# A change to a kernel

A Trainium2 kernel in raw Bass. Each change is traced through the code before it is run; then its result is given, and at the end why.

## The inputs

From the reference program:

~~~python
kernel_name = 'mk_seq_postln_d2_jaxref_r8_5b15f9'
~~~

The reference program's inputs, by name, type and shape:

~~~text
L0_attn_x: float32 [1, 1024, 512]
L0_attn_w_attn: float32 [1536, 512]
L0_attn_w_proj: float32 [512, 512]
L0_attn_adapter_wte: float32 [10, 512]
L0_attn_gating: float32 [1]
L0_ffn_Wq: float32 [64, 512]
L0_ffn_Wr: float32 [48, 64]
L0_ffn_aux_keys: float32 [128, 64]
L0_ffn_aux_values: float32 [128, 512]
L0_ffn_Wvd: float32 [32, 512]
L0_ffn_Wvu: float32 [512, 32]
L0_ffn_Wu1: float32 [128, 512]
L0_ffn_bu1: float32 [128]
L0_ffn_Wu2: float32 [1, 128]
L0_ffn_bu2: float32 [1]
L0_ffn_gate_w1: float32 []
L0_ffn_gate_bias: float32 []
L0_ffn_log_rel: float32 [128]
L1_attn_Wq: float32 [512, 512]
L1_attn_Wk: float32 [512, 128]
L1_attn_Wv: float32 [512, 128]
L1_attn_Wo: float32 [512, 512]
L1_ffn_gate_w: float32 [1376, 512]
L1_ffn_up_w: float32 [1376, 512]
L1_ffn_down_w: float32 [512, 1376]
L1_ffn_gate_scale: float32 []
L1_ffn_up_scale: float32 []
L1_ffn_down_scale: float32 []
~~~

## The kernel

This version passes the check below. Parts that the changes do not touch are left out, as marked.

~~~python
from contextlib import ExitStack
import numpy as np
import concourse.bass as bass
from concourse import mybir
F32 = mybir.dt.float32
BF16 = mybir.dt.bfloat16
F32R = mybir.dt.float32r
ALU = mybir.AluOpType
ACT = mybir.ActivationFunctionType
AX = mybir.AxisListType.X
P = 128
T, C = 1024, 512
H, D = 32, 16
NT = T // P
KC = C // P
CH = T // 512
R = 4
# ... lines 18 to 26 stand in the diff
AW = HPT * ADP
BOT, RDIM, NSLOT, VB, HU = 64, 48, 128, 32, 128
INTER = 1376
NI = -(-INTER // P)
# ... lines 31 to 36 stand in the diff
M_TMP, M_WD, M_GH, M_RAW, M_WIN, M_GL = 49152, 61440, 83968, 129024, 137216, 153600
# ... lines 38 to 44 stand in the diff
        ap = ap.bitcast(dtype)
    if len(dims) > 1:
        names = "abcd"[:len(dims)]
        ap = ap.rearrange(f"p ({' '.join(names)}) -> p {' '.join(names)}",
                          **{k: int(v) for k, v in zip(names, dims)})
    return ap
class Chain:
    def __init__(self, engine, semaphore):
        self.engine, self.semaphore, self.count = engine, semaphore, 0
# ... lines 54 to 61 left out
def build(nc, d, out):
    with ExitStack() as stack:
        base = -(-nc.sbuf_base // 32) * 32
        stack.enter_context(nc.sbuf_tensor("fence", [P, MAP_END // 4], F32))
        def at(name, offset, shape, dtype=F32):
            return nc.alloc_sbuf_tensor_at(name, shape, dtype, offset=base + offset)
        x_tok = at("x_tok", M_X, [P, NT, C])
        xT = at("xT", M_XT, [P, KC, T])
        v_tok = at("v_tok", M_V, [P, NT, C])
        arena_o = at("arena_o", M_O, [P, 8192])
        arena_x = at("arena_x", M_XT, [P, 4096])
        arena_s = at("arena_s", M_S, [P, 12288])
        arena_p = at("arena_p", M_P, [P, 4096])
        v_grp = at("v_grp", M_VG, [P, 2, NT, R, VW])
        arena_w = at("arena_w", M_W, [P, 6144])
# ... lines 77 to 85 stand in the diff
                 enumerate((M_S + 20480, M_W + 4096))]
        x1_hl = [at("x1_h", M_XT, [P, KC, T], F32R), at("x1_l", M_S + 32768, [P, KC, T], F32R)]
        wo_hl = [[at(f"wo{n}_h", M_W + 16384, [P, KC, C], F32R),
                  at(f"wo{n}_l", M_F + 8192 * n, [P, KC, C], F32R)] for n in range(2)]
# ... lines 90 to 101 stand in the diff
        av_b = view(small, 1728, [KC, NSLOT])
        wvd_b = view(small, 3776, [KC, VB])
        wvu_b = view(small, 4288, [C], parts=VB)
# ... lines 105 to 110 left out
        ones = view(small, 8932, [P])
        eps = view(small, 9444, [1])
        ad = dict(
            a_rep=view(arena_f, 8192, [KC, AW]),
            ak_bd=view(arena_f, 9472, [KC, AW]),
            av_bd=view(arena_f, 10752, [KC, P], parts=AW),
            hm_k=view(arena_f, 12800, [HPT]),
            hm_v=view(arena_f, 12832, [HPT], parts=AW),
# ... lines 119 to 130 stand in the diff
                (wu2_b, d["f_wu2T"]), (bu1_b, d["f_bu1"]), (logrel_b, d["f_logrel"]),
                *[(scal[:, n:n + 1], d[k]) for n, k in enumerate(
                    ["f_bu2", "f_gate_w1", "f_gate_bias", "gating", "s_gate", "s_up", "s_down"])],
            ]))
        x_loaded = nc.alloc_semaphore("x_loaded")
# ... lines 136 to 142 stand in the diff
        lookup(nc, x_tok, xT, arena_o, arena_s, arena_p, w1_raw, w1_hl, x1_hl, ident, ones, eps, psum,
# ... lines 144 to 158 stand in the diff
class Phase:
    def __init__(self, nc, name, recycle=False):
        self.nc, self.name, self.stack, self.sems = nc, name, ExitStack(), []
        self.recycle = recycle
    def __enter__(self):
        return self
    def sem(self, name):
        self.sems.append(self.nc.alloc_semaphore(f"{self.name}_{name}"))
        return self.sems[-1]
# ... lines 168 to 174 left out
def products(pe, out, lhs, rhs, before=None):
# ... lines 176 to 181 left out
def load_and_project(nc, d, layer, m):
    nk = 4 if layer == 0 else 1
    n_out = C + nk * P + (C if layer == 0 else P)
    w = view(m["arena_w"], 0, [KC, n_out])
# ... lines 186 to 195 stand in the diff
    t_sin = view(m["arena_o"], 24576, [2, 512])
# ... lines 197 to 210 stand in the diff
    def batch_of(n):
        return next(b for b, (first, end) in enumerate(batches) if first <= n < end)
    def cut_of(piece):
        kind, k, n0 = piece
        return [a[:, k, n0:n0 + 512] for a in ((x_raw, xh, xl) if kind == "x" else (w, wh, wl))]
    n_units = len(units)
    ad = m["ad"] if layer == 0 else None
    def rotated(n):
        kind, t, c = units[n]
        return q_rot[:, t, 512 * c:512 * c + 512] if kind == "q" else k_rot[:, n % 2, :]
    with Phase(nc, f"proj{layer}") as ph:
        aux_loaded, tables = ph.sem("aux_loaded"), [ph.sem(f"tables{c}") for c in range(CH)]
# ... lines 223 to 230 stand in the diff
        arrived = [ph.sem(f"arrived{n}") for n in range(len(batches) if layer == 0 else 0)]
        cut_h, cut_l = ph.sem("cut_h"), ph.sem("cut_l")
        block = ph.block()
        @block.sync
        def _(sp):
            def load_tables(c):
                cs = slice(512 * c, 512 * c + 512)
                sp.dma_start(cos[:, cs], d[f"cos{layer}"][:, cs]).then_inc(tables[c], 16)
                sp.dma_start(sin[:, cs], d[f"sin{layer}"][:, cs]).then_inc(tables[c], 16)
            for n, (kind, k, n0) in enumerate(pieces):
                if n == 2 * KC:
                    sp.dma_start(rot, d["rot"]).then_inc(rot_loaded, 16)
# ... lines 243 to 246 left out
            if layer == 1:
                sp.dma_start(rot, d["rot"]).then_inc(rot_loaded, 16)
                load_tables(0)
            load_tables(1)
            if layer == 0:
# ... lines 252 to 256 left out
                for dst, src in ((m["ident"][:, :], d["ident"]),
                                 (view(m["arena_f"], 0, [KC, C]), d["wo0"].rearrange("(k p) n -> p k n", p=P)),
                                 *m["small_loads"]):
                    if len(dst.shape) == 3 and len(src.shape) == 2:
                        src = src.rearrange("p (k n) -> p k n", k=KC)
                    sp.dma_start(dst, src).then_inc(aux_loaded, 16)
# ... lines 263 to 287 stand in the diff
            def rotate(n):
                pe.wait_ge(raw_ready, n + 1)
# ... lines 290 to 293 left out
                pe.matmul(psum[:, 2 + n % 2, :], rot, raw[:, n % 2, :], start=True, stop=True)\
                    .then_inc(rot_ready, 1)
            for n, (kind, t, c) in enumerate(units):
# ... lines 297 to 303 stand in the diff
                         [lambda k, a=a: a[:, k, 512 * c:512 * c + 512] for a in (xh, xl)],
                         (lambda k: pe.wait_ge(cut_l, 2 * k + 2)) if layer == 0 and n == 0 else None)\
# ... lines 306 to 309 left out
            if layer == 0:
                pe.wait_ge(ad_loaded, 48)
                pe.wait_ge(cut_l, len(pieces))
# ... lines 313 to 334 left out
        def _(act):
            def high(n):
                act.wait_ge(sum_ready, n + 1)
                if n >= 2:
                    act.wait_ge(stored[n % 2], 16 * NPART * (n // 2))
                act.copy(parts[:, n % 2, 0, :], rotated(n)).then_inc(hi_ready, 1)
            def cut_high(n):
                first, end = batches[batch_of(n)]
                act.wait_ge(arrived[batch_of(n)], 16 * (end - first))
# ... lines 344 to 362 left out
            for c in range(CH if layer == 1 else 0):
                act.wait_ge(v_ready, CH + c + 1)
                act.copy(v_tok[:, 4 * c:4 * c + 4, 0:P],
                         psum[:, 6 + c, :].rearrange("p (t f) -> p t f", f=P)).then_inc(v_copied, 1)
# ... lines 367 to 376 stand in the diff
                raw_piece, h, lo = cut_of(pieces[n])
                dve.tensor_tensor(lo, raw_piece, h.bitcast(F32), ALU.subtract).then_inc(cut_l, 1)
            for n in range(min(len(pieces), 2 * KC)):
                cut_low(n)
            for n, (kind, t, c) in enumerate(units):
                if c not in [u[2] for u in units[:n]]:
                    dve.wait_ge(tables[c], 32)
                if 2 * KC + 2 * n < len(pieces):
                    cut_low(2 * KC + 2 * n)
# ... lines 386 to 395 stand in the diff
                    low(n - 1)
            low(n_units - 1)
            if layer == 0:
                dve.wait_ge(ad_loaded, 48)
                dve.wait_ge(ad_ready, 1)
                dve.tensor_tensor(
# ... lines 402 to 405 left out
                    .broadcast_to([P, KC, HPT, ADP]), ALU.mult).then_inc(ad_spread, 1)
                dve.tensor_tensor(
# ... lines 408 to 410 left out
                    .broadcast_to([AW, KC, HPT, D]), ALU.mult).then_inc(ad_spread, 1)
                dve.wait_ge(ad_spread, 2)
        @block.gpsimd
        def _(pool):
            if layer == 0:
# ... lines 416 to 453 stand in the diff
    HT = NT // 2
    prob = [view(arena_o, 16384 + 5120 * n, [HT, H * ADP]) for n in range(2)]
    pT = view(arena_o, 16384 + 10240, [2, KC, P], parts=AW)
    mx, y_ad = ad["mx"], ad["y"]
# ... lines 458 to 466 left out
    def heads(a):
        return a.rearrange("p t (h a) -> p t h a", a=ADP)
    with Phase(nc, "adapter") as ph:
        wo_cut = ph.sem("wo_cut")
        scores_ready, shifted, exped, prob_ready = (ph.sem(n) for n in
# ... lines 472 to 486 left out
        def _(pe):
            for what, n in order:
                if what == "scores":
# ... lines 490 to 496 left out
                    last.then_inc(scores_ready, 1)
                    continue
                if what == "y":
                    pe.wait_ge(turn_taken, turns.index(("T", n)) + 1)
# ... lines 501 to 510 left out
                bank = 4 + turn % 2
# ... lines 512 to 522 left out
        def _(act):
            for what, n in order:
# ... lines 525 to 527 left out
                if what in "VT":
                    turn = turns.index((what, n))
                    bank = 4 + turn % 2
                    act.wait_ge(turn_ready, turn + 1)
                    if what == "V":
                        act.copy(v_tok[:, n, :], psum[:, bank, :]).then_inc(turn_taken, 1)
# ... lines 534 to 538 left out
                if what == "V" and n in (0, 2):
                    half = n // 2
                    act.wait_ge(shifted, half + 1)
# ... lines 542 to 544 left out
        def _(dve):
            link = Chain(dve, chain_s)
            for half in range(2):
                dve.wait_ge(scores_ready, half + 1)
                if half:
                    dve.wait_ge(prob_ready, half)
# ... lines 551 to 554 left out
                dve.tensor_tensor(prob_h, ps, mx.rearrange("p t (h o) -> p t h o", o=1)
                                  .broadcast_to(wide), ALU.subtract).then_inc(shifted, 1)
                dve.wait_ge(exped, half + 1)
                dve.wait_ge(shifted, half + 1)
# ... lines 559 to 561 left out
                dve.tensor_tensor(prob_h, prob_h, mx.rearrange("p t (h o) -> p t h o", o=1)
                                  .broadcast_to(wide), ALU.mult).then_inc(prob_ready, 1)
def cut_weights(pool, cut, raw, hl):
    for k in range(KC):
        pool.tensor_copy(hl[0][:, k, :], raw[:, k, :]).then_inc(cut, 1)
        pool.wait_ge(cut, 2 * k + 1)
# ... lines 568 to 628 stand in the diff
    def turn_entry(u):
        return first_entry[u + 1] + lists[u + 1].index("T")
    blocks = [(u, kt) for u, (c, _) in enumerate(steps) for kt in range(n_tiles[c])]
    def first_column(c, kt):
# ... lines 633 to 643 stand in the diff
        block = ph.block()
        @block.sync
        def _(sp):
# ... lines 647 to 667 stand in the diff
                if number >= len(RING):
                    pe.wait_ge(qk_taken, number - len(RING) + 1)
                bank = RING[number % len(RING)]
# ... lines 671 to 712 stand in the diff
                n = first_exp[u] + 2 * kt
                o = first_column(c, kt)
                if kt >= 4 * c:
                    pe.wait_ge(masked, 8 * u + 2 * (kt - 4 * c) + 2)
# ... lines 717 to 758 left out
        def _(act):
            def exp(u, b):
                n = first_exp[u] + b
                o = first_column(steps[u][0], b // 2)
                act.wait_ge(scores_ready, n + 1)
# ... lines 764 to 768 left out
            def copy_o(u):
                c, g = steps[u]
                act.wait_ge(pv_done, first_exp[u + 1])
# ... lines 772 to 779 left out
        def _(dve):
            def join_max(u):
                dve.wait_ge(qk_taken, first_entry[u] + len(lists[u]))
                dve.tensor_tensor(mx[:, u % 2, 0, :], mx[:, u % 2, 0, :], mx[:, u % 2, 1, :], ALU.max)\
                    .then_inc(max_joined, 1)
            for b in range(NU + 1):
                if b == NU:
                    join_max(b - 1)
                for n, what in enumerate(lists[b]):
# ... lines 789 to 791 left out
                    bank = RING[number % len(RING)]
                    dve.wait_ge(qk_ready, number + 1)
# ... lines 794 to 801 stand in the diff
                        dve.wait_ge(max_ready, b - 1)
# ... lines 803 to 809 stand in the diff
        def _(pool):
            def load_v(u):
                n = n_tiles[steps[u][0]]
# ... lines 813 to 825 stand in the diff
                    pool.wait_ge(qk_taken, first_entry[u] + len(lists[u]))
                if u >= 2:
# ... lines 828 to 834 stand in the diff
                split_max(u)
            for u, (c, g) in enumerate(steps):
                for b in range(8 * c, 8 * c + 8):
                    n = first_exp[u] + b
# ... lines 839 to 841 left out
                    pool.affine_select(out=tri, in_=tri, compare_op=ALU.is_ge, fill=0.0, base=0,
                                       pattern=[[0, 2], [1, P]], channel_multiplier=-1).then_inc(masked, 1)
# ... lines 844 to 854 left out
def finish_attention(nc, layer, d, x_loaded, x_tok, xT, y_ad, arena_o, arena_s, w_next, wo_next,
# ... lines 856 to 861 left out
    with Phase(nc, f"fin{layer}") as ph:
# ... lines 863 to 925 left out
        def _(act):
            for s in range(NT + 4):
# ... lines 928 to 934 left out
                if 0 <= s - 2 < NT:
                    t = s - 2
                    act.wait_ge(var_ready, t + 1)
                    norm_root(act, stats[:, t % 2, :], eps).then_inc(dev_ready, 1)
# ... lines 939 to 998 left out
def lookup(nc, x_tok, xT, arena_o, arena_s, arena_p, w_raw, w_hl, x_hl, ident, ones, eps, psum,
# ... lines 1000 to 1005 left out
    at = view(arena_o, 16384, [NT, NSLOT])
# ... lines 1007 to 1022 left out
    with Phase(nc, "lookup") as ph:
# ... lines 1024 to 1050 left out
        def _(pe):
# ... lines 1052 to 1068 left out
            pe.matmul(psum[:, 6, 0:1], ones, lvs, start=True, stop=True).then_inc(mean_ready, 1)
# ... lines 1070 to 1111 left out
        def _(act):
# ... lines 1113 to 1137 left out
            for s in range(NT + 3):
# ... lines 1139 to 1145 left out
                if 1 <= s <= NT:
                    t = s - 1
                    act.wait_ge(row_var, t + 1)
                    norm_root(act, stats2[:, t % 2, :], eps).then_inc(dev_ready, 1)
                if s >= 3:
# ... lines 1151 to 1156 left out
                    act.copy(x_hl[0][:, :, P * t:P * t + P], src).then_inc(xT_copied, 1)
        @block.vector
        def _(dve):
# ... lines 1160 to 1194 left out
            dve.tensor_tensor(rest, at, mxs.rearrange("p (t o) -> p t o", o=1)
                              .broadcast_to([P, NT, NSLOT]), ALU.subtract).then_inc(shifted, 1)
# ... lines 1197 to 1226 left out
class SwigluArrays:
    def __init__(self, nc, at):
        self.nc = nc
        self.raw = at("ff_raw", M_RAW, [P, 2, 2 * KC * P])
        self.w_hl = [at(f"ff_w{n}", M_WIN + 8192 * n, [P, 2, 2 * KC * P], F32R) for n in range(2)]
        self.g_hl = [at(f"ff_g{n}", m, [P, NI, T], F32R) for n, m in enumerate((M_GH, M_GL))]
        self.wd_raw = at("ff_wd_raw", M_WD, [P, NI, C])
        self.wd_hl = [at(f"ff_wd{n}", M_XT + NI * C * 4 * n, [P, NI, C], F32R) for n in range(2)]
        self.silu = at("ff_silu", M_TMP, [P, 2, 512])
        self.h = at("ff_h", M_ROWS, [P, 2, C])
        self.prod = at("ff_prod", M_TMP + 4096, [P, 2, 512])
        self.stats = at("ff_stats", M_ROWS + 4096, [P, 2, 9])
        self.w_high, self.w_low = nc.alloc_semaphore("ff_w_high"), nc.alloc_semaphore("ff_w_low")
        self.arrived = [nc.alloc_semaphore(f"ff_arrived{n}") for n in range(2)]
        self.wd_arrived = nc.alloc_semaphore("ff_wd_arrived")
        self.in_weighed = nc.alloc_semaphore("ff_in_weighed")
        self.low_in = at("ff_low_in", M_ROWS + 4224, [P, NI])
        self.low_out = at("ff_low_out", M_ROWS + 4288, [P, NI])
        self.low_all = at("ff_low_all", M_ROWS + 4352, [P, 1])
        self.flags = at("ff_flags", M_ROWS + 4384, [1, NI + 1])
        self.probe = at("ff_probe", M_TMP + 8192, [P, 512], F32R)
        self.probe_low = [at(f"ff_probe_low{n}", m, [P, 512])
                          for n, m in enumerate((M_TMP + 10240, M_ROWS + 4608))]
# ... lines 1250 to 1254 left out
    def cut_high(self, engine, copy, i):
        engine.wait_ge(self.arrived[i % 2], 16 * (i // 2 + 1))
        copy(self.w_hl[0][:, i % 2, :], self.raw[:, i % 2, :]).then_inc(self.w_high, 1)
# ... lines 1258 to 1275 left out
def swiglu(nc, d, x_tok, x_hl, ff, s_gate, s_up, s_down, ones, eps, psum, out):
    rows = [min(P, INTER - P * i) for i in range(NI)]
    with Phase(nc, "swiglu") as ph:
        chain_s, stored = ph.sem("chain"), ph.sem("stored")
# ... lines 1280 to 1302 left out
        def _(pe):
# ... lines 1304 to 1314 left out
            for i in range(NI):
# ... lines 1316 to 1318 left out
                for c in range(CH):
# ... lines 1320 to 1322 left out
                    def products(a, b, ks):
                        for u in range(2):
                            for k in ks:
                                col = P * (KC * u + k)
# ... lines 1327 to 1366 left out
        def _(act):
            def high(n):
# ... lines 1369 to 1376 left out
            def weigh_out(k):
# ... lines 1378 to 1380 left out
                low = ff.probe_low[k % 2][0:rows[k], :]
# ... lines 1382 to 1467 left out
def _constants():
    cos0, sin0 = _rope(10000.0)
    cos1, sin1 = _rope(500000.0)
    rot = np.zeros((P, P), np.float32)
# ... lines 1472 to 1479 left out
def kernel(**inputs):
# ... lines 1481 to 1484 left out
    col = lambda v: np.broadcast_to(np.asarray(v).reshape(1, -1), (P, np.asarray(v).size)).copy()
# ... lines 1486 to 1507 left out
    for name, v in d.items():
        v = np.ascontiguousarray(v)
        arrays[f"in_{name}"] = v
        aps[name] = nc.dram_tensor(f"in_{name}", v.shape, mybir.dt.from_np(v.dtype),
                                   kind="ExternalInput").ap()
# ... lines 1513 to 1516 left out
~~~

## The check

Each version is built for the chip and then run in the instruction-level simulator with its race detector on. The run must end, and the outputs must be finite and agree with the reference within bounds. A version can fail by a data race, a semaphore race, a deadlock, NaN or inf, wrong values, a read of memory that it has not written, or a refusal by the build. The simulator fills memory that was never written with NaN and refuses most reads of bytes that still belong to an earlier tile.

## Change 1, to the kernel above

~~~diff
--- before.py
+++ after.py
@@ -18,9 +18,9 @@
 NG = H // R
 KV1 = 8
 NPART = 3
-KS = NPART * D
-KM = KS + 2
-NS = 4
+PAIRS = [(0, 0), (1, 0), (2, 0), (0, 1), (1, 1), (0, 2)]
+KS = len(PAIRS) * D
+KM = KS + NPART
 VW = 32
 ADP = 10
 HPT = P // D
@@ -31,6 +31,7 @@
 EPS = 1e-5
 BIG = 1e30
 NP_RING = 8
+NS = 4
 M_X, M_XT, M_V, M_O, M_S = 0, 16384, 32768, 49152, 81920
 M_P, M_VG, M_W, M_F, M_SMALL, M_ID = 131072, 147456, 155648, 180224, 196608, 207040
 MAP_END = 208064
@@ -38,7 +39,7 @@
 M_ROWS = 198656
 def view(arena, offset, dims, dtype=F32, parts=P):
     n = int(np.prod(dims))
-    size = 2 if dtype == BF16 else 4
+    size = 4 if dtype == F32 else 2
     assert offset % 4 == 0 and (n * size) % 4 == 0
     ap = arena[0:parts, offset // 4:offset // 4 + n * size // 4]
     if dtype != F32:
@@ -77,9 +78,8 @@
         arena_f = at("arena_f", M_F, [P, 4096])
         small = at("small", M_SMALL, [P, 2600])
         ident = at("ident", M_ID, [P, P])
-        pick = at("pick", M_ID + 512, [P, P], F32R)
-        pick_high = at("pick_high", M_SMALL + 9472, [P, P], F32R)
-        maskb = stack.enter_context(nc.sbuf_tensor("maskb", [P, P], F32R))
+        ident_b = at("ident_b", M_ID + 512, [P, P], BF16)
+        maskb = at("maskb", M_ID + 768, [P, P], BF16)
         w0_hl = [at(f"w0_{n}", M_S + 24576 * n, [P, KC, 3 * C], F32R) for n in range(2)]
         x0_hl = [at("x0_h", M_XT, [P, KC, T], F32R), at("x0_l", M_X, [P, KC, T], F32R)]
         w1_hl = [at(f"w1_{n}", m, [P, KC, C + 2 * P], F32R) for n, m in
@@ -90,12 +90,10 @@
         yT_hl = [at(f"yT_{n}", M_S + 16384 + 4096 * n, [P, 2, KC, P], F32R) for n in range(2)]
         x2_hl = [at("x2_h", M_XT, [P, KC, T], F32R), at("x2_l", M_V, [P, KC, T], F32R)]
         psum = stack.enter_context(nc.psum_tensor("psum", [P, 8, 512], F32))
-        q_parts = [nc.dram_tensor(f"q_parts{n}", [H, KS, T], F32, kind="Internal").ap()
+        q_parts = [nc.dram_tensor(f"q_parts{n}", [H, NPART, D, T], BF16, kind="Internal").ap()
                    for n in range(2)]
-        k_parts = [nc.dram_tensor(f"k_parts{n}", [h, KM, T], F32, kind="Internal").ap()
+        k_parts = [nc.dram_tensor(f"k_parts{n}", [NPART, D, h, T], BF16, kind="Internal").ap()
                    for n, h in ((0, H), (1, KV1))]
-        q_st = [at(f"q_st{n}", M_S, [P, NS, 2, 512], F32R) for n in range(2)]
-        k_st = [at(f"k_st{n}", M_S + 16384, [P, NS, pairs, T], F32R) for n, pairs in ((0, 2), (1, 1))]
         wq_b = view(small, 0, [KC, BOT])
         wr_b = view(small, 1024, [RDIM], parts=BOT)
         akey_b = view(small, 1216, [NSLOT], parts=BOT)
@@ -119,12 +117,12 @@
             mx=view(arena_f, 12864, [NT // 2, H]),
             y=view(arena_w, 0, [NT, C]))
         att = Phase(nc, "att0", recycle=True)
-        stacked = StackedOperands(att, 0, q_st[0], k_st[0], q_parts[0], k_parts[0])
+        stacked = StackedOperands(att, 0, arena_s, q_parts[0], k_parts[0])
         load_and_project(nc, d, 0, dict(
             ad=ad, stacked=stacked,
             x_tok=x_tok, v_tok=v_tok, arena_o=arena_o, arena_p=arena_p, arena_w=arena_w,
-            arena_f=arena_f, ident=ident, pick=pick, pick_high=pick_high, maskb=maskb, psum=psum, v_grp=v_grp,
-            w_hl=w0_hl, x_hl=x0_hl, q_parts=q_parts[0], k_parts=k_parts, ones=ones, eps=eps,
+            arena_f=arena_f, ident=ident, ident_b=ident_b, maskb=maskb, psum=psum, v_grp=v_grp,
+            w_hl=w0_hl, x_hl=x0_hl, q_parts=q_parts[0], k_parts=k_parts[0], ones=ones, eps=eps,
             small_loads=[
                 (wq_b, d["f_wqT"]), (wr_b, d["f_wrT"]), (akey_b, d["f_akeyT"]), (av_b, d["f_avT"]),
                 (wvd_b, d["f_wvdT"]), (wvu_b, d["f_wvuT"]), (wu1_b, d["f_wu1T"]),
@@ -136,7 +134,7 @@
         wo = [view(arena_f, 8192 * n, [KC, C]) for n in range(2)]
         adapter(nc, d, ad, x_loaded, x_tok, v_tok, w0_hl, x0_hl, arena_o, ident, gating, psum, stacked,
                 wo[0], wo_hl[0])
-        attention(nc, 0, att, stacked, arena_o, arena_p, arena_x, v_tok, v_grp, ident, (pick, pick_high), maskb, psum)
+        attention(nc, 0, att, stacked, arena_o, arena_p, arena_x, v_tok, v_grp, ident_b, maskb, psum)
         w1_raw = view(v_tok[:, :, :].rearrange("p t c -> p (t c)"), 0, [KC, C + 2 * P])
         finish_attention(nc, 0, d, x_loaded, x_tok, xT, ad["y"], arena_o, arena_s, w1_raw, wo[1],
                          wo_hl[0], yT_hl, ident, eps, psum, None, None)
@@ -144,15 +142,15 @@
                wq_b, wr_b, akey_b, av_b, wvd_b, wvu_b, wu1_b, wu2_b, bu1_b, logrel_b,
                bu2, gate_w1, gate_bias, wo[1], wo_hl[1])
         att = Phase(nc, "att1", recycle=True)
-        stacked = StackedOperands(att, 1, q_st[1], k_st[1], q_parts[1], k_parts[1])
+        stacked = StackedOperands(att, 1, arena_s, q_parts[1], k_parts[1])
         load_and_project(nc, d, 1, dict(
             stacked=stacked,
             x_tok=x_tok, v_tok=v_tok, arena_o=arena_o, arena_p=arena_p, arena_w=arena_w,
-            arena_f=arena_f, ident=ident, pick=pick, pick_high=pick_high, maskb=maskb, psum=psum, v_grp=v_grp,
-            w_hl=w1_hl, x_hl=x1_hl, q_parts=q_parts[1], k_parts=k_parts, ones=ones, eps=eps,
+            arena_f=arena_f, ident=ident, ident_b=ident_b, maskb=maskb, psum=psum, v_grp=v_grp,
+            w_hl=w1_hl, x_hl=x1_hl, q_parts=q_parts[1], k_parts=k_parts[1], ones=ones, eps=eps,
             small_loads=[]))
         ff = SwigluArrays(nc, at)
-        attention(nc, 1, att, stacked, arena_o, arena_p, arena_x, v_tok, v_grp, ident, (pick, pick_high), maskb, psum)
+        attention(nc, 1, att, stacked, arena_o, arena_p, arena_x, v_tok, v_grp, ident_b, maskb, psum)
         finish_attention(nc, 1, d, None, x_tok, xT, None, arena_o, arena_s, None, None, wo_hl[1],
                          yT_hl, ident, eps, psum, x2_hl, ff)
         swiglu(nc, d, x_tok, x2_hl, ff, s_gate, s_up, s_down, ones, eps, psum, out)
@@ -186,10 +184,8 @@
     v_T = view(m["arena_w"], 0, [CH, 512])
     cos = view(m["arena_p"], 0, [T])
     sin = view(m["arena_p"], 4096, [T])
-    parts = view(m["arena_p"], 8192, [2, 2, 512], F32R)
-    rot = view(m["arena_f"], 13824 if layer == 0 else 0, [P])
-    minus = view(m["arena_f"], 14336, [512], parts=2 * H)
-    q_parts, k_parts = m["q_parts"], m["k_parts"][layer]
+    parts = view(m["arena_p"], 8192, [2, NPART, 512], BF16)
+    rot = view(m["arena_p"], 8192 + 6144, [P])
     q_rot = view(m["arena_o"], 0, [KC, T])
     raw = view(m["arena_o"], 16384, [2, 512])
     t_cos = view(m["arena_o"], 20480, [2, 512])
@@ -197,14 +193,13 @@
     k_rot = view(m["arena_o"], 28672, [2, 512])
     psum, v_tok, (wh, wl), (xh, xl) = m["psum"], m["v_tok"], m["w_hl"], m["x_hl"]
     x_raw = v_tok[:, :, :].rearrange("p t c -> p (t c)").rearrange("p (k n) -> p k n", k=KC)
-    units = []
-    for c in range(CH):
-        both = [[("q", t, c) for t in range(KC)], [("k", t, c) for t in range(nk)]]
-        units += both[layer] + both[1 - layer]
+    units = [("q", t, c) for c in range(CH) for t in range(KC)]
+    keys = [("k", t, c) for c in range(CH) for t in range(nk)]
+    units = units + keys if layer == 0 else keys + sorted(units, key=lambda u: u[1])
     pieces = []
     if layer == 0:
         pieces += [(kind, k, 0) for k in range(KC) for kind in "xw"]
-        for kind, n0 in (("w", C), ("x", 512), ("w", 2 * C)):
+        for kind, n0 in (("x", 512), ("w", C), ("w", 2 * C)):
             pieces += [(kind, k, n0) for k in range(KC)]
     batches = [(n, n + 2) for n in range(0, 2 * KC, 2)] \
         + [(n, n + KC) for n in range(2 * KC, len(pieces), KC)]
@@ -223,8 +218,8 @@
         rot_loaded = ph.sem("rot_loaded")
         proj_ready, raw_ready, rot_ready = ph.sem("proj_ready"), ph.sem("raw_ready"), ph.sem("rot_ready")
         cos_ready, sin_ready, sum_ready = ph.sem("cos_ready"), ph.sem("sin_ready"), ph.sem("sum_ready")
-        hi_ready, lo_ready = ph.sem("hi_ready"), ph.sem("lo_ready")
-        minus_stored = ph.sem("minus_stored")
+        hi_ready, res_ready, mid_ready = ph.sem("hi_ready"), ph.sem("res_ready"), ph.sem("mid_ready")
+        lo_ready = ph.sem("lo_ready")
         stored = [ph.sem("stored0"), ph.sem("stored1")]
         v_ready, v_copied, consts = ph.sem("v_ready"), ph.sem("v_copied"), ph.sem("consts")
         ad_loaded, ad_ready, ad_spread = ph.sem("ad_loaded"), ph.sem("ad_ready"), ph.sem("ad_spread")
@@ -263,25 +258,19 @@
                     n_aux += 1
             for n, (kind, t, c) in enumerate(units):
                 sp.wait_ge(lo_ready, n + 1)
-                hs, cs = slice(HPT * t, HPT * t + HPT), slice(512 * c, 512 * c + 512)
-                for j, part in enumerate((0, 0, 1) if kind == "q" else (0, 1, 0)):
-                    sp.dma_start((q_parts if kind == "q" else k_parts)[hs, D * j:D * j + D, cs],
-                                 parts[:, n % 2, part, :].bitcast(F32)).then_inc(stored[n % 2], 16)
-                if layer == 0 and n == 0:
-                    sp.wait_ge(consts, 7)
-                    for k_dst in m["k_parts"]:
-                        heads = k_dst.shape[0]
-                        for c in range(CH):
-                            sp.dma_start(k_dst[:, KS:KM, 512 * c:512 * c + 512], minus[0:2 * heads, :])\
-                                .then_inc(minus_stored, 16)
-                if layer == 1 and n == 5:
+                for j in range(NPART):
+                    hs, cs = slice(HPT * t, HPT * t + HPT), slice(512 * c, 512 * c + 512)
+                    sp.dma_start(m["q_parts"][hs, j, :, cs] if kind == "q" else
+                                 m["k_parts"][j, :, hs, cs].rearrange("d h t -> h d t"),
+                                 parts[:, n % 2, j, :]).then_inc(stored[n % 2], 16)
+                if layer == 1 and n == 6:
                     for side in range(2):
                         sp.wait_ge(stored[side], 16 * NPART * 2)
                     m["stacked"].load_first(sp)
             m["stacked"].stored = [(s, 16 * NPART * (n_units // 2)) for s in stored]
             if layer == 0:
                 m["stacked"].wait_stored(sp)
-                sp.wait_ge(minus_stored, 16 * 2 * CH)
+            if layer == 0:
                 sp.wait_ge(aux_loaded, 16 * n_aux)
         @block.tensor
         def _(pe):
@@ -297,7 +286,7 @@
                 if n >= 2:
                     pe.wait_ge(raw_ready, n - 1)
                 if layer == 0 and n > 0:
-                    pe.wait_ge(cut_l, KC * (4 if c else 2 if kind == "q" else 3))
+                    pe.wait_ge(cut_l, KC * ((2 if c == 0 else 3) if kind == "q" else 4))
                 col = (0 if kind == "q" else C) + P * t
                 products(pe, psum[:, n % 2, :],
                          [lambda k, a=a: a[:, k, col:col + P] for a in (wh, wl)],
@@ -367,10 +356,10 @@
         @block.vector
         def _(dve):
             def low(n):
-                dve.wait_ge(hi_ready, n + 1)
-                if n >= 2:
-                    dve.wait_ge(stored[n % 2], 16 * NPART * (n // 2))
-                dve.tensor_tensor(parts[:, n % 2, 1, :], rotated(n), parts[:, n % 2, 0, :].bitcast(F32),
+                dve.wait_ge(res_ready, n + 1)
+                dve.tensor_copy(parts[:, n % 2, 1, :], t_cos[:, n % 2, :]).then_inc(mid_ready, 1)
+                dve.wait_ge(mid_ready, n + 1)
+                dve.tensor_tensor(parts[:, n % 2, 2, :], t_cos[:, n % 2, :], parts[:, n % 2, 1, :],
                                   ALU.subtract).then_inc(lo_ready, 1)
             def cut_low(n):
                 dve.wait_ge(cut_h, n + 1)
@@ -386,10 +375,12 @@
                     cut_low(2 * KC + 2 * n + 1)
                 dve.wait_ge(raw_ready, n + 1)
                 if n >= 2:
-                    dve.wait_ge(sum_ready, n - 1)
+                    dve.wait_ge(lo_ready, n - 1)
                 dve.tensor_tensor(t_cos[:, n % 2, :], raw[:, n % 2, :],
                                   cos[:, 512 * c:512 * c + 512], ALU.mult).then_inc(cos_ready, 1)
                 dve.wait_ge(rot_ready, n + 1)
+                if n >= 2:
+                    dve.wait_ge(sum_ready, n - 1)
                 dve.tensor_tensor(t_sin[:, n % 2, :], psum[:, 2 + n % 2, :],
                                   sin[:, 512 * c:512 * c + 512], ALU.mult).then_inc(sin_ready, 1)
                 if n >= 1:
@@ -416,38 +407,28 @@
                 pool.memset(m["v_grp"][:, :, :, :, D:VW], 1.0).then_inc(consts, 1)
                 pool.memset(m["ones"], 1.0).then_inc(consts, 1)
                 pool.memset(m["eps"], EPS).then_inc(consts, 1)
-                pool.memset(m["maskb"][:, :].bitcast(F32), 0.0).then_inc(consts, 1)
-                pool.memset(m["pick"][:, :].bitcast(F32), 0.0).then_inc(consts, 1)
-                pool.memset(m["pick_high"][:, :].bitcast(F32), 0.0).then_inc(consts, 1)
-                pool.memset(minus, -1.0).then_inc(consts, 1)
-                for t in range(2):
-                    half = slice(64 * t, 64 * t + 64)
-                    low_keys, high_keys = m["maskb"][half, 0:64], m["maskb"][half, 64:P]
-                    pool.wait_ge(consts, 7 + 4 * t + (1 if t else 0))
-                    pool.affine_select(out=low_keys, in_=low_keys.bitcast(F32), compare_op=ALU.is_ge, fill=-BIG, base=0,
-                                       pattern=[[-1, 64]], channel_multiplier=1).then_inc(consts, 1)
-                    pool.affine_select(out=high_keys, in_=high_keys.bitcast(F32), compare_op=ALU.is_ge, fill=-BIG,
-                                       base=62, pattern=[[0, 64]], channel_multiplier=-1)\
-                        .then_inc(consts, 1)
-                    pool.affine_select(out=m["pick_high"][half, :], in_=m["pick_high"][half, :].bitcast(F32),
-                                       compare_op=ALU.not_equal, fill=1.0, base=64, pattern=[[-1, P]],
-                                       channel_multiplier=1).then_inc(consts, 1)
-                    pool.affine_select(out=m["pick"][half, :], in_=m["pick"][half, :].bitcast(F32),
-                                       compare_op=ALU.not_equal, fill=1.0, base=0, pattern=[[-1, P]],
-                                       channel_multiplier=1).then_inc(consts, 1)
-                    pool.wait_ge(consts, 11 + 5 * t)
-                    pool.affine_select(out=m["pick"][half, :], in_=m["pick"][half, :].bitcast(F32),
-                                       compare_op=ALU.is_ge, fill=1.0, base=100 * 63 - 64,
-                                       pattern=[[1, P]], channel_multiplier=-100).then_inc(consts, 1)
-                pool.wait_ge(consts, 17)
+                pool.memset(m["maskb"][:, :], 0.0).then_inc(consts, 1)
+                pool.memset(m["ident_b"][:, :], 0.0).then_inc(consts, 1)
+                pool.wait_ge(consts, 5)
+                pool.affine_select(out=m["maskb"][:, :], in_=m["maskb"][:, :], compare_op=ALU.is_ge,
+                                   fill=-BIG, base=0, pattern=[[-1, P]], channel_multiplier=1)\
+                    .then_inc(consts, 1)
+                pool.affine_select(out=m["ident_b"][:, :], in_=m["ident_b"][:, :],
+                                   compare_op=ALU.not_equal, fill=1.0, base=0, pattern=[[-1, P]],
+                                   channel_multiplier=1).then_inc(consts, 1)
+                pool.wait_ge(consts, 7)
             for n, (kind, t, c) in enumerate(units):
                 s = n % 2
                 pool.wait_ge(cos_ready, n + 1)
                 pool.wait_ge(sin_ready, n + 1)
                 if kind == "k" and n >= 2:
-                    pool.wait_ge(lo_ready, n - 1)
+                    pool.wait_ge(hi_ready, n - 1)
                 pool.tensor_tensor(rotated(n), t_cos[:, s, :], t_sin[:, s, :], ALU.add)\
                     .then_inc(sum_ready, 1)
+                pool.wait_ge(sum_ready, n + 1)
+                pool.wait_ge(hi_ready, n + 1)
+                pool.tensor_tensor(t_cos[:, s, :], rotated(n), parts[:, s, 0, :], ALU.subtract)\
+                    .then_inc(res_ready, 1)
 def adapter(nc, d, ad, x_loaded, x_tok, v_tok, w_hl, x_hl, arena_o, ident, gating, psum, stacked,
             wo_raw, wo_hl):
     q_rot = view(arena_o, 0, [KC, T])
@@ -568,61 +549,63 @@
         pool.tensor_tensor(hl[1][:, k, :], raw[:, k, :], hl[0][:, k, :].bitcast(F32), ALU.subtract)\
             .then_inc(cut, 1)
 class StackedOperands:
-    def __init__(self, ph, layer, q_st, k_st, q_parts, k_parts):
-        self.layer, self.q, self.k = layer, q_st, k_st
-        self.q_parts = q_parts.rearrange("(g p t) r s -> g t r p s", p=2, t=2)
-        self.k_parts = k_parts.rearrange("(g p t) r s -> g t r p s", p=2, t=2) if layer == 0 else k_parts
+    def __init__(self, ph, layer, arena_s, q_parts, k_parts):
+        self.q_parts, self.k_parts = q_parts, k_parts
+        self.kr = R if layer == 0 else 1
+        self.q = view(arena_s, 0, [NS, R * 512], BF16)
+        self.k = view(arena_s, 16384, [NS, self.kr * T], BF16)
         self.q_loaded = [ph.sem(f"q_loaded{s}") for s in range(NS)]
         self.k_loaded = [ph.sem(f"k_loaded{s}") for s in range(NS)]
     def wait_stored(self, engine):
         for sem, value in self.stored:
             engine.wait_ge(sem, value)
-    def load(self, sp, u):
+    def load_q(self, sp, u):
         g, c = divmod(u, CH)
-        s, n = u % NS, 512 * (c + 1)
-        for t in range(2):
-            sp.dma_start(self.q[64 * t:64 * t + KS, s, :, :].bitcast(F32),
-                         self.q_parts[g, t, :, :, 512 * c:n]).then_inc(self.q_loaded[s], 16)
-            if self.layer == 0:
-                sp.dma_start(self.k[64 * t:64 * t + KM, s, :, 0:n].bitcast(F32),
-                             self.k_parts[g, t, :, :, 0:n]).then_inc(self.k_loaded[s], 16)
-            else:
-                sp.dma_start(self.k[64 * t:64 * t + KM, s, 0, 0:n].bitcast(F32),
-                             self.k_parts[g, :, 0:n]).then_inc(self.k_loaded[s], 16)
+        for j0, n in ((0, 3), (3, 2), (5, 1)):
+            sp.dma_start(
+                self.q[D * j0:D * (j0 + n), u % NS, :].rearrange("p (h t) -> p h t", h=R),
+                self.q_parts[R * g:R * g + R, 0:n, :, 512 * c:512 * c + 512]
+                .rearrange("h j d t -> j d h t")).then_inc(self.q_loaded[u % NS], 16)
+    def load_k(self, sp, g):
+        for kp, (j0, n) in enumerate(((0, 3), (3, 2), (5, 1))):
+            sp.dma_start(
+                self.k[D * j0:D * (j0 + n), g % NS, :],
+                self.k_parts[kp, :, self.kr * g:self.kr * g + self.kr, :]
+                .rearrange("(o d) h t -> o d (h t)", o=1).broadcast_to([n, D, self.kr * T]))\
+                .then_inc(self.k_loaded[g % NS], 16)
     def load_first(self, sp):
-        for u in range(self.first):
-            self.load(sp, u)
-    @property
-    def first(self):
-        return NS if self.layer == 0 else 1
-def attention(nc, layer, phase, stacked, arena_o, arena_p, arena_x, v_tok, v_grp, ident, picks, maskb,
+        for u in range(NS):
+            self.load_q(sp, u)
+            if u % CH == 0:
+                self.load_k(sp, u // CH)
+def attention(nc, layer, phase, stacked, arena_o, arena_p, arena_x, v_tok, v_grp, ident_b, maskb,
               psum):
-    q_st, k_st, q_loaded, k_loaded = stacked.q, stacked.k, stacked.q_loaded, stacked.k_loaded
+    q_st, k_st, q_loaded, k_loaded, kr = stacked.q, stacked.k, stacked.q_loaded, stacked.k_loaded, stacked.kr
     scale = float(D) ** -0.5
     pr = [view(a, 4096 * n, [2, 512]) for a in (arena_p, arena_x) for n in range(NP_RING // 2)]
     o_raw = view(arena_o, 0, [NG, T])
-    vr = R if layer == 0 else 1
-    vw = vr * D
+    vw = kr * D
     n_tiles = [4 * (c + 1) for c in range(CH)]
     steps = [(c, g) for g in range(NG) for c in range(CH)]
     NU = len(steps)
     first_exp = [sum(2 * n_tiles[c] for c, _ in steps[:u]) for u in range(NU + 1)]
     RING = (4, 5, 7)
-    def key_pair(p):
-        return p if layer == 0 else 0
+    TURN_AT = 4
+    def key_head(r):
+        return r if layer == 0 else 0
     def pieces(u):
         c = steps[u][0]
         out = []
         for i in range(4):
             for kc in range(c):
                 out += [(i, (r,), kc, 512) for r in range(R)]
-            heads = [(0, 2), (1, 3)] if i < 2 else [(r,) for r in range(R)]
+            heads = [(0, 1), (2, 3)] if i < 2 else [(r,) for r in range(R)]
             out += [(i, hs, c, P * (i + 1)) for hs in heads]
         return out
     def entries(b):
         out = pieces(b) if b < NU else []
         if b >= 1:
-            out.insert(min(3, len(out)), "T")
+            out.insert(min(TURN_AT, len(out)), "T")
         return out
     lists = [entries(b) for b in range(NU + 1)]
     first_entry = [sum(len(x) for x in lists[:b]) for b in range(NU + 2)]
@@ -633,11 +616,13 @@
         return max(0, P * kt - 512 * c)
     with phase as ph, ExitStack() as own:
         mx = own.enter_context(nc.sbuf_tensor(f"mx{layer}", [P, 2, CH, R * 4], F32))
-        mst = own.enter_context(nc.sbuf_tensor(f"mst{layer}", [P, 2, 2, 2, 8], F32R))
-        mT = own.enter_context(nc.sbuf_tensor(f"mT{layer}", [2 * R * 4, 2, P], F32))
+        md = own.enter_context(nc.sbuf_tensor(f"md{layer}", [P, R * 4], F32))
+        mst = own.enter_context(nc.sbuf_tensor(f"mst{layer}", [P, 2, NPART, R * 4], BF16))
+        mT = own.enter_context(nc.sbuf_tensor(f"mT{layer}", [NPART * R * 4, 2, P], BF16))
         max_loaded = [ph.sem(f"max_loaded{s}") for s in range(NS)]
         qk_ready, qk_taken = ph.sem("qk_ready"), ph.sem("qk_taken")
         max_joined, max_high, max_ready = ph.sem("max_joined"), ph.sem("max_high"), ph.sem("max_ready")
+        max_rest, max_mid, rows = ph.sem("max_rest"), ph.sem("max_mid"), ph.sem("rows")
         scores_ready, exp_ready = ph.sem("scores_ready"), ph.sem("exp_ready")
         masked, pv_done = ph.sem("masked"), ph.sem("pv_done")
         o_copied, vg_ready = ph.sem("o_copied"), ph.sem("vg_ready")
@@ -647,21 +632,23 @@
             def load_max(u):
                 s = u % NS
                 sp.wait_ge(qk_taken, turn_entry(u) + 1)
-                for t in range(2):
-                    sp.dma_start(q_st[64 * t + KS:64 * t + KM, s, :, :].bitcast(F32)
-                                 .rearrange("j p n -> j (p n)").rearrange("j (i q) -> j i q", q=P),
-                                 mT[16 * t:16 * t + 16, u % 2, :]).then_inc(max_loaded[s], 16)
+                sp.dma_start(q_st[KS:KM, s, :].rearrange("j (a q) -> j a q", q=P), mT[:, u % 2, :])\
+                    .then_inc(max_loaded[s], 16)
             if layer == 1:
                 stacked.wait_stored(sp)
-            for u in range(stacked.first, NS):
-                stacked.load(sp, u)
+            for g in range(CH, NS):
+                stacked.load_k(sp, g)
             load_max(0)
             for u in range(NU):
                 if u + 1 < NU:
                     load_max(u + 1)
                 if u + NS < NU:
                     sp.wait_ge(scores_ready, first_exp[u + 1])
-                    stacked.load(sp, u + NS)
+                    stacked.load_q(sp, u + NS)
+                g, c = divmod(u, CH)
+                if c == 1 and g + NS < NG:
+                    sp.wait_ge(scores_ready, first_exp[u + 1])
+                    stacked.load_k(sp, g + NS)
         @block.tensor
         def _(pe):
             def entry(number, b, what):
@@ -671,42 +658,41 @@
                 if what == "T":
                     u = b - 1
                     pe.wait_ge(max_ready, u + 1)
-                    pe.transpose(psum[0:2 * R * 4, bank, 0:P],
-                                 mst[:, u % 2, :, :].bitcast(F32).rearrange("p t j i -> p (t j i)"), ident[:, :])\
+                    pe.transpose(psum[0:NPART * R * 4, bank, 0:P // 2].bitcast(BF16),
+                                 mst[:, u % 2, :, :].rearrange("p j a -> p (j a)"), ident_b[:, :])\
                         .then_inc(qk_ready, 1)
                     return
                 i, heads, kc, width = what
-                s, c = b % NS, steps[b][0]
+                g, c = divmod(b, CH)
                 if number == first_entry[b]:
-                    pe.wait_ge(q_loaded[s], 32 * (b // NS + 1))
-                    pe.wait_ge(k_loaded[s], 32 * (b // NS + 1))
+                    pe.wait_ge(q_loaded[b % NS], 48 * (b // NS + 1))
+                    if c == 0:
+                        pe.wait_ge(k_loaded[g % NS], 48 * (g // NS + 1))
                 for n, r in enumerate(heads):
-                    p, rows = r // 2, slice(64 * (r % 2), 64 * (r % 2) + KS)
                     end = width * (n + 1)
+                    at = T * key_head(r) + 512 * kc
                     last = pe.matmul(psum[:, bank, width * n:end],
-                                     q_st[rows, s, p, P * i:P * i + P],
-                                     k_st[rows, s, key_pair(p), 512 * kc:512 * kc + width],
-                                     start=True, stop=kc < c)
+                                     q_st[0:KS, b % NS, 512 * r + P * i:512 * r + P * i + P],
+                                     k_st[0:KS, g % NS, at:at + width], start=True, stop=kc < c)
                     if kc == c:
-                        half = slice(64 * (r % 2), 64 * (r % 2) + 64)
-                        pe.matmul(psum[:, bank, end - P:end], picks[0][half, :], maskb[half, :],
-                                  start=False, stop=False)
-                        last = pe.matmul(psum[:, bank, end - 64:end], picks[1][half, :],
-                                         maskb[half, 0:64], start=False, stop=True)
+                        last = pe.matmul(psum[:, bank, end - P:end], ident_b[:, :], maskb[:, :],
+                                         start=False, stop=True)
                 last.then_inc(qk_ready, 1)
             def scores(u, kt, p):
-                s, c = u % NS, steps[u][0]
+                g, c = divmod(u, CH)
                 n = first_exp[u] + 2 * kt + p
                 o = first_column(c, kt)
                 if kt == 0 and p == 0:
-                    pe.wait_ge(max_loaded[s], 32 * (u // NS + 1))
+                    pe.wait_ge(max_loaded[u % NS], 16 * (u // NS + 1))
+                    if u == 0:
+                        pe.wait_ge(rows, NS)
                 if n >= 2:
                     pe.wait_ge(exp_ready, n - 1)
                 for t in range(2):
-                    rows = slice(64 * t, 64 * t + KM)
-                    last = pe.matmul(psum[:, 2 * (n % 2) + t, o:512],
-                                     k_st[rows, s, key_pair(p), P * kt:P * kt + P],
-                                     q_st[rows, s, p, o:512], start=True, stop=True)
+                    r = 2 * p + t
+                    at = T * key_head(r) + P * kt
+                    last = pe.matmul(psum[:, 2 * (n % 2) + t, o:512], k_st[0:KM, g % NS, at:at + P],
+                                     q_st[0:KM, u % NS, 512 * r + o:512 * r + 512], start=True, stop=True)
                 last.then_inc(scores_ready, 1)
             def values(u, kt):
                 c = steps[u][0]
@@ -794,8 +780,8 @@
                     if what == "T":
                         u = b - 1
                         if u >= 2:
-                            dve.wait_ge(max_loaded[(u - 2) % NS], 32 * ((u - 2) // NS + 1))
-                        dve.tensor_copy(mT[:, u % 2, :], psum[0:2 * R * 4, bank, 0:P]).then_inc(qk_taken, 1)
+                            dve.wait_ge(max_loaded[(u - 2) % NS], 16 * ((u - 2) // NS + 1))
+                        dve.tensor_copy(mT[:, u % 2, :], psum[0:NPART * R * 4, bank, 0:P // 2].bitcast(BF16)).then_inc(qk_taken, 1)
                         continue
                     i, heads, kc, width = what
                     if n == 0 and b >= 2:
@@ -803,7 +789,7 @@
                     src = psum[:, bank, 0:width * len(heads)]
                     if len(heads) > 1:
                         src = src.rearrange("p (h k) -> p h k", h=len(heads))
-                    col = 8 * (heads[0] % 2) + 4 * (heads[0] // 2) + i
+                    col = 4 * heads[0] + i
                     dve.tensor_reduce(mx[:, b % 2, kc, col:col + 4 * len(heads) - 3:4], src, AX, ALU.max)\
                         .then_inc(qk_taken, 1)
         @block.gpsimd
@@ -813,13 +799,12 @@
                 g = steps[u][1]
                 if u >= 2:
                     pool.wait_ge(pv_done, first_exp[u - 1])
-                pool.tensor_copy(v_grp[:, u % 2, 0:n, 0:vr, 0:D],
+                pool.tensor_copy(v_grp[:, u % 2, 0:n, 0:kr, 0:D],
                                  v_tok[:, 0:n, vw * g:vw * g + vw]
                                  .rearrange("p t (r f) -> p t r f", f=D)).then_inc(vg_ready, 1)
             def split_max(u):
                 s, c = u % 2, steps[u][0]
-                m = mx[:, s, 0, :].rearrange("p (t i) -> p t i", t=2)
-                high, low = mst[:, s, :, 0, :], mst[:, s, :, 1, :]
+                m, (high, mid, low) = mx[:, s, 0, :], [mst[:, s, j, :] for j in range(NPART)]
                 if c == 1:
                     pool.wait_ge(max_joined, u // CH + 1)
                 else:
@@ -828,7 +813,14 @@
                     pool.wait_ge(qk_ready, turn_entry(u - 2) + 1)
                 pool.tensor_copy(high, m).then_inc(max_high, 1)
                 pool.wait_ge(max_high, u + 1)
-                pool.tensor_tensor(low, m, high.bitcast(F32), ALU.subtract).then_inc(max_ready, 1)
+                pool.tensor_tensor(md[:, :], m, high, ALU.subtract).then_inc(max_rest, 1)
+                pool.wait_ge(max_rest, u + 1)
+                pool.tensor_copy(mid, md[:, :]).then_inc(max_mid, 1)
+                pool.wait_ge(max_mid, u + 1)
+                pool.tensor_tensor(low, md[:, :], mid, ALU.subtract).then_inc(max_ready, 1)
+            for s in range(NS):
+                pool.memset(k_st[KS:KM, s, :], -1.0).then_inc(rows, 1)
+            pool.wait_ge(rows, NS)
             for u in range(2):
                 load_v(u)
             for u in range(2):
~~~

### Trace

1. Diff in order.
   - Constants: six part pairs, KS = 96, KM = 99.
   - `view`: element size is 2 for any dtype other than F32.
   - `ident_b` and `maskb` (BF16) at M_ID+512 and M_ID+768. `pick`, `pick_high` and the old stacked tensors go.
   - DRAM parts become BF16 with new axes.
   - Projection: `parts` in three BF16 pieces, `rot` in arena_p, new unit and piece order, `res_ready` and `mid_ready`, three stores per unit, `minus` gone.
   - `StackedOperands`: q and k views of arena_s, load counts of 48, k loaded per group.
   - Attention: `md`, `mst`, `mT`, `rows`, BF16 transpose in banks 4/5/7, one max DMA, new columns, T at index 4.

2. Space. `parts` is 2·3·512·2 = 6144 bytes at 8192, ending at 14336. `rot` takes 14336..14848 of 16384. `ident_b` takes M_ID+512..768 and `maskb` 768..1024, which is exactly MAP_END 208064. `small` ends at 207008, below M_ID. `mT` halves to 512 bytes, `md` adds 64, and the separate `maskb` tensor goes, so the total shrinks.

3. Does `view` break an F32R caller? The printed F32R caller was `parts`, now BF16; the hi/lo pairs come from `at`. Left-out callers are not judged.

4. Arena_s overlap. q is 4·2048·2 = 16384 bytes. Layer 0 k is 4·4096·2 = 32768, ending at 49152, the old footprint, so the adapter's unseen guard covers at least what it covered before. In layer 1 k slots are 2048 bytes: slots 0 and 1 at 16384..20480, slots 2 and 3 at 20480..24576, on top of `w1` at M_S+20480. Does `load_first` touch those while PE still reads w1? It runs u = 0..3 and calls `load_k` at u = 0 and 2, so g = 0 and 1 only. Groups 2 and 3 load in attention, after the projection phase. The q slots end at 16384, where projection 1 holds nothing. The overlap is avoided.

5. Layer 1 prefetch data. Units are k0, k1, q(0,0), q(0,1), then t = 1. `load_first` needs heads 0..7 in both halves, units 0..3. At n = 6 SP waits for 96 on both sides: units 0 and 2, units 1 and 3. Could unit 4 help to fill stored[0]? ACT's `high(4)` first waits for 16·3·2 = 96, and unit 4 cannot be stored before that. The wait is unambiguous.

6. Layer 0 projection order. Pieces: 0..7 x/w, 8..11 x at 512, 12..15 w at C, 16..19 w at 2C. Thresholds are 8 for q c=0, 12 for q c=1, 16 for keys. DVE cuts two per unit, n = 0 through n = 5, before they are needed. Each threshold names the pieces its matmuls read.

7. New residual chain, n = 0: pool sums into `rotated`, waits for `sum_ready` 1 and `hi_ready` 1, overwrites `t_cos`, increments `res_ready`. DVE copies to part 1, waits for `mid_ready` 1, writes part 2. At n = 2 DVE waits for `lo_ready` 1 before writing `t_cos`, and `sum_ready` 1 before `t_sin`. Is `k_rot` overwritten under pool's own subtraction at n-2? `cos_ready` n+1 follows `lo_ready` n-1, which follows that `res_ready`. ACT's read is covered by `hi_ready` n-1.

8. DVE's `low` lost its wait on `stored`. Can it overwrite parts still in a DMA? `res_ready` n+1 follows `hi_ready` n+1, and ACT waited for `stored[n % 2]` before that. The order is transitive. At n = 15 the same holds with 48·7 = 336.

9. Could the added pool wait on `hi_ready` deadlock? `high(n)` needs `sum_ready` n+1, already posted, and the store of n-2. That store needs low(n-2), done by DVE in iteration n-1. Of Pool's sums, DVE's sin(n) needs only those through sum(n-2). No cycle in the printed lines; ACT's interleaving is left out.

10. Constants: five memsets, wait 5, two selects on different tensors, wait 7. `maskb` keeps row ≥ column, so the identity product puts -1e30 on later keys. The count agrees.

11. Stores and loads. q goes to [8,16,512] in h,d,t order from 128 partitions; k is rearranged to h,d,t. q load: rows 0..47 are parts 0,1,2; 48..79 parts 0,1; 80..95 part 0. k load broadcasts part 0 three times, part 1 twice, part 2 once. The pairs match PAIRS. The SBUF side has partitions only in its first dimension. The Trainium skill's DMA page states that a source may repeat. Three DMAs give 48 for each q and k load.

12. Rows 96..98 of k: pool memsets all four slots to -1 at start partition 96. Loads write only 0..95, so the rows survive. PE waits for `rows` ≥ 4 before the first 99-row matmul. The qk matmuls read 0..95 only.

13. Slot reuse. At iteration u SP waits for `scores_ready` ≥ first_exp[u+1], then loads q for u+4. k for g+4 loads at c = 1 only, after both halves have read it. u = 1 loads g = 4, needed at b = 8 with threshold 96; the last, u = 7, loads g = 7. `load_max(u+1)` writes the slot of u-3, freed by the wait in iteration u-3.

14. Max layout. Reduce columns are 4·head+i; pair (0,1) with i = 1 gives slice 5:10:4, columns 5 and 9. The transpose gives rows 16j+a, and the DMA sends them to row 96+j, columns 128a = 512r+128i. These match `q_st`. It writes 128 BF16 in 64 fp32 words; the Trainium skill's PSUM page says a transpose writes the input dtype and places elements right for even aligned runs. DVE reads BF16, which is legal.

15. Is single-buffered `md` overwritten while the low part of u is read? `split_max(u+1)` needs all of lists[u+1] taken, directly or through `max_joined`. That list includes T(u), whose transpose waited for `max_ready` u+1. Ordered for u = 0 and every later u. `mst` reuse waits for the transpose two steps back, and `mT` reuse for 16 per max load, matching one DMA.

16. Two heads in one bank: (0,1) at i = 1 uses 256+256 columns. Head 0's product and mask finish before head 1's start clears bits, and cleared bits leave data. T moves from index 3 to 4, later than before, so a join placed for index 3 still precedes it; the call's own line is left out.

17. Weighing. Three-part splits keep about 24 bits, so values should hold. The riskiest access is the layer 1 early load beside live w1; the `if u % CH == 0` line restricts it to slots 0 and 1. No fault is found. The remaining doubt is in left-out ACT and PE interleaving and other `view` callers. The forecast is a pass.

Verdict before the run: it passes the check (chance of passing: 85 in 100).

### Result

The version passed the check. It also gave the right result on a Trainium2 chip.

## Why change 1 passed

A near version failed with a data race:

~~~text
RaceCondition: Serialization hazard (Pool instruction with Q7 core 0 writing SBUF partitions 96-111 then Pool instruction with Q7 core 6 writing SBUF partitions 96-111): the earlier instruction is Pool instruction #56 and engine Pool is only synchronized with Pool instructions through #52 when the current instruction issues; two Q7 cores both reading, or both writing, the same 16 SBUF partitions at the same time can corrupt data and hang the Pool engine (seen on trn2 hardware). Make the Pool engine wait for the earlier instruction's completion before it issues the current one.
Earlier instruction:
[cut]
~~~

From that version to this one:

~~~diff
--- before.py
+++ after.py
@@ -821,4 +821,5 @@
             for s in range(NS):
                 pool.memset(k_st[KS:KM, s, :], -1.0).then_inc(rows, 1)
+            pool.wait_ge(rows, NS)
             for u in range(2):
                 load_v(u)
~~~

The easiest place to break is the head of the Pool stream in attention. `pool.memset(k_st[KS:KM, s, :], -1.0)` starts at partition 96, since KS = 6·16. Counted from that start, Q7 core 0 writes partitions 96 to 98. Next comes `load_v(u)`, whose `pool.tensor_copy(v_grp[:, u % 2, ...` starts at partition 0, so core 6 writes partitions 96-111. The bytes differ, but the same 16 partitions are written by two cores.

The printed line `pool.wait_ge(rows, NS)` before the first `load_v` makes Pool wait for all four memsets, each of which increments `rows`. The near version differs by that line alone. Its message names this pair of cores and partitions: Pool instruction #56, with Pool synchronized only through #52. Number #56 is likely the last of the four memsets and the later instruction likely the first `load_v` copy, since the message is cut.

PE's own `pe.wait_ge(rows, NS)` orders the data for the matmuls but does not hold back Pool's first `load_v` copy. The deciding rule, on two cores accessing the same 16 partitions, comes from the message. The Trainium skill's GPSIMD page supplies the ground: consecutive Pool instructions are not a barrier between Q7 cores. The four memsets share one start, so the same core serves them all.

The trace in hindsight. The forecast was right, but no step examined the deciding hazard. Step 12 noted "start partition 96" and closed it only with PE's wait on `rows`; it never compared that start with the start-0 copy in `load_v`, nor quoted Pool's own wait.

Step 14 is false: "slice 5:10:4, columns 5 and 9". For heads (0, 1) and i = 1, `col = 4 * heads[0] + i` is 1, and the slice is 1:6:4, columns 1 and 5. The layout conclusion still holds.

Steps 3, 9 and 16 left doubts on unprinted lines: other `view` callers, ACT's interleaving and the place of the join. The pass clears them for this build, and the chip run gave right values. Steps 5, 13 and 15 recount correctly.

To carry over. When a change adds a Pool instruction that starts at a partition other than 0, work out which Q7 cores it puts on which 16 partitions, and look for a Pool wait between it and a neighbouring Pool instruction with a different start, even if the bytes are disjoint.
